# A change to a kernel

A Trainium2 kernel in raw Bass. Each change is traced through the code before it is run; then its result is given, and at the end why.

## The inputs

From the reference program:

~~~python
kernel_name = 'mk_decoder_postln_d4_seqx_r8_060aa7'
~~~

The reference program's inputs, by name, type and shape:

~~~text
x: float32 [32, 128, 128]
ctx_1024: float32 [32, 77, 128]
mask_SxS2_fk1: float32 [128, 77]
mask_BxSxS2_ik0: int32 [32, 128, 77]
L0_attn_Wq: float32 [128, 128]
L0_attn_Wk: float32 [128, 128]
L0_attn_Wv: float32 [128, 128]
L0_attn_Wo: float32 [128, 128]
L0_xattn_Wq1: float32 [8, 128, 16]
L0_xattn_Wk1: float32 [8, 128, 16]
L0_xattn_Wv1: float32 [8, 128, 16]
L0_xattn_Wo1: float32 [128, 128]
L0_xattn_Wq2: float32 [8, 128, 16]
L0_xattn_Wk2: float32 [8, 128, 16]
L0_xattn_Wv2: float32 [8, 128, 16]
L0_xattn_Wo2: float32 [128, 128]
L0_xattn_E1: float32 [64, 128]
L0_xattn_D1: float32 [128, 64]
L0_xattn_E2: float32 [64, 128]
L0_xattn_D2: float32 [128, 64]
L0_xattn_g1: float32 [128]
L0_xattn_b1: float32 [128]
L0_xattn_g2: float32 [128]
L0_xattn_b2: float32 [128]
L0_xattn_g3: float32 [128]
L0_xattn_b3: float32 [128]
L0_ffn_Wr: float32 [128, 32]
L0_ffn_br: float32 [32]
L0_ffn_Wg_s: float32 [128, 64]
L0_ffn_bg_s: float32 [64]
L0_ffn_Wu_s: float32 [128, 64]
L0_ffn_bu_s: float32 [64]
L0_ffn_Wd_s: float32 [64, 128]
L0_ffn_bd_s: float32 [128]
L0_ffn_Wg: float32 [32, 128, 64]
L0_ffn_bg: float32 [32, 64]
L0_ffn_Wu: float32 [32, 128, 64]
L0_ffn_bu: float32 [32, 64]
L0_ffn_Wd: float32 [32, 64, 128]
L0_ffn_bd: float32 [32, 128]
L1_attn_w_q: float32 [16, 128, 64]
L1_attn_w_k: float32 [16, 128, 64]
L1_attn_w_v: float32 [16, 128, 64]
L1_attn_w_o: float32 [1024, 128]
L1_xattn_Wq: float32 [128, 128]
L1_xattn_bq: float32 [128]
L1_xattn_Wk: float32 [128, 128]
L1_xattn_bk: float32 [128]
L1_xattn_Wv: float32 [128, 128]
L1_xattn_bv: float32 [128]
L1_xattn_Wo: float32 [128, 128]
L1_xattn_bo: float32 [128]
L1_ffn_w1_w: float32 [512, 128]
L1_ffn_w1_s: float32 [512]
L1_ffn_w2_w: float32 [512, 128]
L1_ffn_w2_s: float32 [512]
L1_ffn_h1_w: float32 [512, 512]
L1_ffn_h1_s: float32 [512]
L1_ffn_h2_w: float32 [512, 512]
L1_ffn_h2_s: float32 [512]
L1_ffn_w3_w: float32 [128, 512]
L1_ffn_w3_s: float32 [128]
L2_attn_Wq: float32 [128, 128]
L2_attn_bq: float32 [128]
L2_attn_Wk: float32 [128, 128]
L2_attn_bk: float32 [128]
L2_attn_Wv: float32 [128, 128]
L2_attn_bv: float32 [128]
L2_attn_Wp: float32 [128, 128]
L2_attn_bp: float32 [128]
L2_xattn_Wq: float32 [128, 128]
L2_xattn_bq: float32 [128]
L2_xattn_Wk: float32 [128, 128]
L2_xattn_bk: float32 [128]
L2_xattn_Wv: float32 [128, 128]
L2_xattn_bv: float32 [128]
L2_xattn_Wo: float32 [128, 128]
L2_xattn_bo: float32 [128]
L2_ffn_gate_W: float32 [8, 128]
L2_ffn_w1_e: float32 [8, 128, 512]
L2_ffn_w3_e: float32 [8, 128, 512]
L2_ffn_w2_e: float32 [8, 512, 128]
L2_ffn_w1_s: float32 [8, 128, 64]
L2_ffn_w3_s: float32 [8, 128, 64]
L2_ffn_w2_s: float32 [8, 64, 128]
L3_attn_Wq: float32 [128, 128]
L3_attn_bq: float32 [128]
L3_attn_Wk: float32 [128, 128]
L3_attn_bk: float32 [128]
L3_attn_Wv: float32 [128, 128]
L3_attn_bv: float32 [128]
L3_attn_Wo: float32 [128, 128]
L3_attn_bo: float32 [128]
L3_attn_rel_emb: float32 [511, 8]
L3_xattn_Wq: float32 [128, 128]
L3_xattn_Wk: float32 [128, 128]
L3_xattn_Wv: float32 [128, 128]
L3_xattn_Wo: float32 [128, 128]
L3_ffn_integration_weight: float32 [128]
L3_ffn_mu: float32 [128]
L3_ffn_router_w1: float32 [128, 32]
L3_ffn_router_b1: float32 [32]
L3_ffn_router_w2: float32 [32, 8]
L3_ffn_router_b2: float32 [8]
L3_ffn_halt_w1: float32 [128, 32]
L3_ffn_halt_b1: float32 [32]
L3_ffn_halt_w2: float32 [32, 1]
L3_ffn_halt_b2: float32 [1]
L3_ffn_expert_w1: float32 [8, 256, 64]
L3_ffn_expert_b1: float32 [8, 64]
L3_ffn_expert_w2: float32 [8, 64, 384]
L3_ffn_expert_b2: float32 [8, 384]
L3_ffn_shared_w1: float32 [256, 64]
L3_ffn_shared_b1: float32 [64]
L3_ffn_shared_w2: float32 [64, 384]
L3_ffn_shared_b2: float32 [384]
L3_ffn_shared_weight: float32 []
L3_ffn_refine_w1: float32 [128, 256]
L3_ffn_refine_b1: float32 [256]
L3_ffn_refine_w2: float32 [256, 128]
L3_ffn_refine_b2: float32 [128]
~~~

## The kernel

This version passes the check below. Parts that the changes do not touch are left out, as marked.

~~~python
from contextlib import ExitStack
import numpy as np
import concourse.bass as bass
from concourse import mybir
F32 = mybir.dt.float32
BF16 = mybir.dt.bfloat16
I32 = mybir.dt.int32
U32 = mybir.dt.uint32
ALU = mybir.AluOpType
ACT = mybir.ActivationFunctionType
AX = mybir.AxisListType
ENG = mybir.EngineType
P = 128
NB = 4
NG = 2
G = range(NG)
T = NB * P
# ... lines 18 to 21 left out
L0A, L0X, L0F, L1A, L1X, L1F, L2A, L2X, L2F, L3A, L3X, L3F = range(12)
LN_KEYS = [L0A, "x1", "x2", "x3", L0X, L0F, L1A, L1X, L1F, L2A, L2X, L2F, L3A, L3X, L3F]
SUB_KEYS = [k for k in LN_KEYS if k != L0X]
XT_KEYS = ["in"] + [k for k in LN_KEYS if k not in ("x3", L3F)]
class Signal:
    def __init__(self, sem, events):
        self.sem = sem
# ... lines 29 to 31 left out
def build(nc, dram, cols, out, steps):
    ctx = ExitStack()
    with ctx:
        def sb(name, shape, dt=F32):
            return ctx.enter_context(nc.sbuf_tensor(name, shape, dt))
        ps = ctx.enter_context(nc.psum_tensor("ps", [P, 8, T], F32))
        sems = []
        def signal(name, events):
            s = ctx.enter_context(nc.semaphore(name))
            sems.append(s)
            return Signal(s, events)
# ... lines 43 to 47 left out
        xT = [sb(f"xT{g}", [P, T]) for g in G]
# ... lines 49 to 56 left out
        const = sb("const", [P, cols["const"]["_width"]])
# ... lines 58 to 60 left out
        w_first = [sb(f"w_{L}", [P, cols[L]["_width"]]) for L in (L0A, L0X)]
        w_even = sb("w_even", [P, max(cols[L]["_width"] for L in range(2, 12, 2))])
        w_odd = sb("w_odd", [P, max(cols[L]["_width"] for L in range(3, 12, 2))])
        ARENA = [10240, 11600]
        arena = [sb(f"arena{k}", [P, ARENA[k]]) for k in range(2)]
        def W(L, name, rows=P):
            o, r, c = cols[L][name]
            t = w_first[L] if L in (L0A, L0X) else (w_even if L % 2 == 0 else w_odd)
            return t[0:r, o:o + c]
        def C(name):
            o, r, c = cols["const"][name]
            return const[0:r, o:o + c]
        ident = C("ident")
        class Carve:
            def __init__(self, k, base=None, start=0):
                self.t, self.o = (arena[k] if base is None else base), start
            def take(self, n, rows=P):
                a = self.t[0:rows, self.o:self.o + n]
                self.o += n
                assert self.o <= self.t.shape[1], self.o
                return a
# ... lines 82 to 88 left out
        y_ready = signal("moments_ready", pairs(LN_KEYS))
        sub_read = signal("sublayer_result_read", pairs(SUB_KEYS))
        rstd_ready = signal("rstd_ready", pairs(LN_KEYS))
        res_ready = signal("residual_ready", pairs(["x1", "x2", "x3", L1X, L2A, L2X, L3A]))
        sub_ready = signal("sublayer_result", pairs(SUB_KEYS))
        xT_psum = signal("transposed_state", pairs(XT_KEYS))
        xT_ready = signal("xT_ready", pairs(XT_KEYS))
# ... lines 96 to 101 stand in the diff
            else:
                pe.wait_ge(x_ready.sem, x_ready[key, g])
            for b in range(NB):
                mm = nc.tensor.transpose(ps[:, 6 + g, b * P:(b + 1) * P], src_of(key)[g][:, b, :], ident)
            mm.then_inc(xT_psum.sem, 1)
        def src_of(key):
            return y_tok if key in ("x1", "x2") else x_tok
        def act_copy_state(act, key, g, out, **kw):
            act.wait_ge(xT_psum.sem, xT_psum[key, g])
            nc.scalar.activation(out, bank(6 + g), ACT.Identity, **kw).then_inc(xT_ready.sem, 1)
# ... lines 112 to 141 left out
        def pool_rstd(pool, key, g):
            pool.wait_ge(y_ready.sem, y_ready[key, g])
            nc.gpsimd.tensor_scalar(rstd_e[g][:, :], mean_var[g][:, :, 1], EPS, None, ALU.add)
            nc.gpsimd.drain()
            nc.gpsimd.tensor_tensor(rstd[g][:, :], rstd_e[g][:, :], minus_half[:, :], ALU.pow)\
                .then_inc(rstd_ready.sem, 1)
        def pool_add_bias(pool, key, before, g, row):
            pool.wait_ge(xT_psum.sem, xT_psum[before, g])
            for b in range(NB):
# ... lines 151 to 244 stand in the diff
            for r in range(4):
                d = dst[g][0:keys, :, r, :].rearrange("p b (q r e) -> p b q r e", q=4, r=4)
# ... lines 247 to 316 stand in the diff
        x_max = [c.take(16) for _ in range(2)]
        x_A = c.take(P)
        x_QT = c.take(P)
        x_BT = [c.take(8 * P).rearrange("p (s m) -> p s m", s=8) for _ in range(2)]
        x_M = [c.take(P) for _ in range(2)]
        x_h = [c.take(T) for g in G]
# ... lines 323 to 345 left out
        def pe_l0x(pe):
# ... lines 347 to 349 left out
            def project(n, j):
                g, b = divmod(j, NB)
                if b == 0:
                    if n == 0:
                        pe_turn_state(pe, L0A, g)
                    key = L0A if n == 0 else "x1"
                    if n == 1:
                        pe_turn_state(pe, "x1", g)
                    pe.wait_ge(xT_ready.sem, xT_ready[key, g])
                if (n, j) >= (0, 2):
                    m = 8 * n + j - 2
                    pe.wait_ge(x_shift.sem, m + 1)
                    pe.wait_ge(x_vs.sem, m + 1)
                cs = slice(b * P, (b + 1) * P)
                if n == 0:
                    mm = nc.tensor.matmul(ps[:, j % 2, 0:3 * P], xT[g][:, cs], W(L0X, "qkv0"), start=True, stop=True)
                else:
                    nc.tensor.matmul(ps[:, j % 2, 0:P], x_yT[g][:, cs], W(L0X, "qkv1")[:, 0:P], start=True, stop=True)
                    if j == 0:
                        pe.wait_ge(ctx_loaded.sem, 32)
                    mm = nc.tensor.matmul(ps[0:KC, j % 2, P:3 * P], ctxT[:, j * KC:(j + 1) * KC],
                                          W(L0X, "qkv1")[:, P:3 * P], start=True, stop=True)
                mm.then_inc(x_qkv.sem, 1)
            def kv(n, j):
# ... lines 374 to 380 left out
                nc.tensor.transpose(ps[:, 5, 0:P], x_D[j % 2][:, 0:P], ident).then_inc(x_ab.sem, 1)
            def heads(n, j):
                pe.wait_ge(x_Am.sem, x_Am[n, j])
                pe.wait_ge(x_qc.sem, x_qc[n, j])
                if (n, j) > (0, 0):
                    pe.wait_ge(x_bm.sem, x_bm[n, j] - 1)
                nc.tensor.matmul(ps[:, 3, 0:P], x_A, x_QT, start=True, stop=True).then_inc(x_bt.sem, 1)
# ... lines 388 to 396 left out
            def hidden(g):
                pe_turn_state(pe, "x2", g)
                pe.wait_ge(xT_ready.sem, xT_ready["x2", g])
# ... lines 400 to 409 left out
            for i in range(len(order) + 3):
                if i < len(order):
                    project(*order[i])
                if 0 <= i - 1 < len(order):
                    kv(*order[i - 1])
                if 0 <= i - 2 < len(order):
                    heads(*order[i - 2])
# ... lines 417 to 423 left out
        def act_l0x(act):
            act.wait_ge(x_fold.sem, 1)
            nc.scalar.activation(x_M[0], ps[:, 4, 0:P], ACT.Copy)
            nc.scalar.activation(x_M[1], ps[:, 4, P:2 * P], ACT.Copy, scale=0.5).then_inc(x_M_ready.sem, 1)
            order = [(n, j) for n in range(2) for j in range(8)]
            for i in range(len(order) + 1):
                if i < len(order):
                    n, j = order[i]
                    g, b = divmod(j, NB)
                    if b == 0 and n == 0:
                        act_copy_state(act, L0A, g, xT[g][:, :])
                    if b == 0 and n == 1:
                        act_copy_state(act, "x1", g, x_yT[g], scale=W(L0X, "g1c"), bias=W(L0X, "b1c"))
# ... lines 437 to 439 left out
                    nc.scalar.activation(x_V[j % 2], ps[:, j % 2, 2 * P:3 * P], ACT.Copy).then_inc(x_vs.sem, 1)
                    nc.scalar.activation(x_D[j % 2], x_D[j % 2], ACT.Exp, scale=0.5).then_inc(x_exp.sem, 1)
                if i >= 1:
                    n, j = order[i - 1]
                    act.wait_ge(x_ab.sem, x_ab[n, j])
                    if i >= 2:
                        act.wait_ge(x_bt.sem, i - 1)
                    nc.scalar.activation(x_QT, ps[:, 5, 0:P], ACT.Copy).then_inc(x_qc.sem, 1)
            for g in G:
# ... lines 449 to 456 stand in the diff
                if (n, j) >= (0, 2):
                    dve.wait_ge(x_ab.sem, x_ab[n, j] - 2)
                d = x_D[j % 2].rearrange("p (h e) -> p h e", e=16)
                s = ps[:, j % 2, 0:2 * P].rearrange("p (h e) -> p h e", e=16)
                m = x_max[j % 2]
                if n == 0:
                    early = C("early").rearrange("p (o e) -> p o e", o=1).to_broadcast([P, 8, 16])
                    nc.vector.tensor_tensor(d[:, 0:8, :], s[:, 0:8, :], early, ALU.add)
                    nc.vector.drain()
                    nc.vector.tensor_reduce(m[:, 0:8], d[:, 0:8, :], AX.X, ALU.max)
                    nc.vector.tensor_reduce(m[:, 8:16], s[:, 8:16, :], AX.X, ALU.max)
                    nc.vector.drain()
                    nc.vector.tensor_tensor(d[:, 0:8, :], d[:, 0:8, :], bcast(m[:, 0:8], 16), ALU.subtract)
                    i = nc.vector.tensor_tensor(d[:, 8:16, :], s[:, 8:16, :], bcast(m[:, 8:16], 16), ALU.subtract)
                else:
                    nc.vector.tensor_reduce(m, s, AX.X, ALU.max)
                    nc.vector.drain()
                    i = nc.vector.tensor_tensor(d, s, bcast(m, 16), ALU.subtract)
                i.then_inc(x_shift.sem, 1)
            def soft(n, j):
# ... lines 477 to 479 left out
                nc.vector.tensor_reduce(m, d, AX.X, ALU.add)
                nc.vector.drain()
                nc.vector.reciprocal(m, m)
                nc.vector.drain()
                nc.vector.tensor_tensor(d, d, bcast(m, 16), ALU.mult).then_inc(x_sm.sem, 1)
            def blocks(n, j):
# ... lines 486 to 488 left out
                nc.vector.tensor_tensor(x_A, ps[:, 2, 0:P], C("block16"), ALU.mult).then_inc(x_Am.sem, 1)
            def spread(n, j):
# ... lines 491 to 493 left out
                src = ps[:, 3, 0:P].rearrange("p (o m s) -> p o m s", o=1, s=8).to_broadcast([P, 8, 16, 8])
# ... lines 495 to 591 left out
        def pe_l0f(pe):
            def route(g):
                pe_turn_state(pe, L0X, g)
                pe.wait_ge(xT_ready.sem, xT_ready[L0X, g])
# ... lines 596 to 636 left out
            pe.wait_ge(w_loaded[L0F].sem, 16)
# ... lines 638 to 654 left out
        def act_l0f(act):
            def affinity(g):
                act.wait_ge(f_bias.sem, f_bias[g])
                nc.scalar.activation(f_rep[g], f_lg[g], ACT.Tanh, scale=0.5).then_inc(f_tanh.sem, 1)
# ... lines 659 to 681 left out
        def copy_result(act, g):
            act.wait_ge(f_acc.sem, f_acc[g])
            nc.scalar.activation(f_sT[g], bank(6 + g), ACT.Identity, bias=W(L0F, "bds")).then_inc(f_copied.sem, 1)
        def dve_l0f(dve):
# ... lines 686 to 712 left out
            dve.wait_ge(w_loaded[L0F].sem, 16)
# ... lines 714 to 772 left out
        def pe_l1a(pe):
            pe.wait_ge(w_loaded[L1A].sem, 16)
            def values(g):
                for b in range(NB):
                    if g and b == 0:
                        pe.wait_ge(b_zc.sem, b_zc[7])
                        pe.wait_ge(b_qkc.sem, b_qkc[10, "k"])
                    if b:
                        pe.wait_ge(b_va.sem, b_va[g, b - 1])
                        pe.wait_ge(b_vd.sem, b_vd[g, b - 1])
                    for k in range(2):
                        mm = nc.tensor.matmul(bank(4 + k), xT[g][:, b * P:(b + 1) * P],
                                              W(L1A, "Wv")[:, T * k:T * k + T], start=True, stop=True)
                    mm.then_inc(b_vp.sem, 1)
            def project(i):
                g, c = BU[i]
                if i == 0 or i == 11:
                    pe.wait_ge(b_va.sem, b_va[g if i else 0, NB - 1])
                    pe.wait_ge(b_vd.sem, b_vd[g if i else 0, NB - 1])
                if i >= 4:
                    pe.wait_ge(b_zc.sem, b_zc[i - 4])
                nc.tensor.matmul(bank(4), W(L1A, "Wq")[:, c * P:(c + 1) * P], xT[g][:, :], start=True, stop=True)\
                    .then_inc(b_qk.sem, 1)
                if i >= 1:
                    pe.wait_ge(b_qkc.sem, b_qkc[i - 1, "k"])
                nc.tensor.matmul(bank(5), W(L1A, "Wk")[:, c * P:(c + 1) * P], xT[g][:, :], start=True, stop=True)\
                    .then_inc(b_qk.sem, 1)
            def scores(i):
                pe.wait_ge(b_qkc.sem, b_qkc[i, "k"])
                if i:
                    pe.wait_ge(b_sub.sem, b_sub[i - 1])
                for b in range(NB):
                    for h in range(2):
                        cs = slice(b * P, (b + 1) * P)
                        mm = nc.tensor.matmul(ps[:, h, cs],
                                              b_q[i % 2][64 * h:64 * h + 64, cs], b_k[i % 2][64 * h:64 * h + 64, cs],
                                              start=True, stop=True, tile_position=(64 * h, 0))
                mm.then_inc(b_sc.sem, 1)
            def turn(i):
# ... lines 812 to 818 left out
            def heads(i):
                g, c = BU[i]
                pe.wait_ge(b_ea.sem, b_ea[i])
                pe.wait_ge(b_ed.sem, b_ed[i])
                if i + 3 < NU:
                    pe.wait_ge(b_qkc.sem, b_qkc[i + 3, "q"])
                elif i:
                    pe.wait_ge(b_zc.sem, b_zc[i - 1])
                for b in range(NB):
                    for h in range(2):
                        mm = nc.tensor.matmul(ps[64 * h:64 * h + 64, 4, b * P:(b + 1) * P],
                                              b_V[:, b, c * P + 64 * h:c * P + 64 * h + 64], b_PT[:, 4 * h + b, :],
                                              start=True, stop=True, tile_position=(0, 64 * h))
                mm.then_inc(b_zp.sem, 1)
# ... lines 833 to 835 left out
                nc.tensor.matmul(bank(6 + g), W(L1A, "Wo")[:, c * P:(c + 1) * P], b_z[i % 2],
                                 start=(c == 0), stop=(c == 7)).then_inc(b_acc.sem, 1)
            pe_turn_state(pe, L0F, 0)
            pe.wait_ge(xT_ready.sem, xT_ready[L0F, 0])
            values(0)
            project(0)
            for i in range(NU + 5):
# ... lines 843 to 848 left out
                if i == 5:
                    pe_turn_state(pe, L0F, 1)
                    pe.wait_ge(xT_ready.sem, xT_ready[L0F, 1])
# ... lines 852 to 862 left out
        def act_l1a(act):
            def project(i):
                act.wait_ge(b_qk.sem, b_qk[i, "q"])
                if i >= 2:
                    act.wait_ge(b_sc.sem, b_sc[i - 2])
                nc.scalar.activation(b_q[i % 2], bank(4), ACT.Copy).then_inc(b_qkc.sem, 1)
                act.wait_ge(b_qk.sem, b_qk[i, "k"])
                nc.scalar.activation(b_k[i % 2], bank(5), ACT.Copy).then_inc(b_qkc.sem, 1)
            def values(g):
                for b in range(NB):
                    act.wait_ge(b_vp.sem, b_vp[g, b])
                    nc.scalar.activation(b_V[:, b, 0:T], bank(4), ACT.Copy).then_inc(b_va.sem, 1)
            def result(g):
                act.wait_ge(b_acc.sem, b_acc[8 * g + 7])
                nc.scalar.activation(b_sub_T[g], bank(6 + g), ACT.Copy).then_inc(b_copied.sem, 1)
# ... lines 878 to 880 left out
            for i in range(NU + 5):
                if i < NU:
                    act.wait_ge(b_sub.sem, b_sub[i])
                    nc.scalar.activation(b_P[i % 3], b_P[i % 3], ACT.Exp, scale=0.125).then_inc(b_exp.sem, 1)
                if 0 <= i - 3 < NU:
# ... lines 886 to 888 left out
                    nc.scalar.activation(b_z[(i - 3) % 2], bank(4), ACT.Copy).then_inc(b_zc.sem, 1)
# ... lines 890 to 902 left out
        def dve_l1a(dve):
            def less_max(i):
# ... lines 905 to 910 left out
                nc.vector.tensor_tensor(b_P[i % 3], s, bcast(b_max[i % 2], P), ALU.subtract).then_inc(b_sub.sem, 1)
            def sums(i):
# ... lines 913 to 915 left out
                nc.vector.reciprocal(b_sum[i % 3], b_sum[i % 3]).then_inc(b_rs.sem, 1)
            def values(g):
                for b in range(NB):
                    dve.wait_ge(b_vp.sem, b_vp[g, b])
                    nc.vector.tensor_copy(b_V[:, b, T:2 * T], bank(5)).then_inc(b_vd.sem, 1)
# ... lines 921 to 935 left out
        def pool_l1a(pool):
            for i in range(NU):
                pool.wait_ge(b_rs.sem, b_rs[i])
                nc.gpsimd.tensor_tensor(b_P[i % 3], b_P[i % 3], bcast(b_sum[i % 3], P), ALU.mult).then_inc(b_nm.sem, 1)
# ... lines 940 to 1010 left out
                mm = nc.tensor.transpose(ps[0:nk, 4 + h // 4, (h % 4) * P:(h % 4 + 1) * P], m["P"][u % 3][:, h, :],
                                         ident)
            mm.then_inc(c_pt.sem, 1)
        def pe_heads(pe, L, u):
            m = CB[L]
            nk = m["nk"]
            j, half = divmod(u, 2)
# ... lines 1018 to 1023 left out
            for i in range(2):
                c0 = 32 * (2 * half + i)
# ... lines 1026 to 1036 left out
        def act_exp(act, L, u, scale):
            act.wait_ge(c_sub.sem, c_sub[L, u])
            p = CB[L]["P"][u % 3]
            nc.scalar.activation(p, p, ACT.Exp, scale=scale).then_inc(c_exp.sem, 1)
        def act_turned(act, L, u):
# ... lines 1042 to 1045 left out
            nc.scalar.activation(CB[L]["PT"][0:nk, 0:4, :], ps[0:nk, 4, :].rearrange("p (m q) -> p m q", m=4),
                                 ACT.Copy).then_inc(c_ea.sem, 1)
# ... lines 1048 to 1051 left out
        def dve_less_max(dve, L, u):
# ... lines 1053 to 1060 left out
            if L in (L2X, L3X):
                j = u // 2
                neg = m["neg"][:, j if L == L3X else 0, :].rearrange("p (r k) -> p r k", r=1).to_broadcast([P, 4, KC])
                scale = float(np.float32(8.0) ** np.float32(0.5 if L == L3X else -0.5))
# ... lines 1065 to 1077 left out
        def dve_sums(dve, L, u):
# ... lines 1079 to 1082 left out
            nc.vector.reciprocal(m["sum"][u % 3], m["sum"][u % 3]).then_inc(c_rs.sem, 1)
# ... lines 1084 to 1093 left out
            nc.gpsimd.tensor_tensor(m["P"][u % 3], m["P"][u % 3], bcast(m["sum"][u % 3], m["nk"]), ALU.mult)\
                .then_inc(c_nm.sem, 1)
        def pe_context(L):
            m = CB[L]
            def run(pe):
# ... lines 1099 to 1101 left out
                    nc.tensor.matmul(ps[:, g, 0:NB * KC], W(L, "Wk"), ctxT[:, cs], start=True, stop=True)
                    for b in range(NB):
                        k0 = (g * NB + b) * KC
                        mm = nc.tensor.matmul(ps[0:KC, 4 + g, b * P:(b + 1) * P], ctxT[:, k0:k0 + KC], W(L, "Wv"),
                                              start=True, stop=True)
                    mm.then_inc(c_kvp.sem, 1)
                def queries(g):
                    pe_turn_state(pe, PREV[L], g)
                    pe.wait_ge(xT_ready.sem, xT_ready[PREV[L], g])
                    nc.tensor.matmul(bank(6 + g), W(L, "Wq"), xT[g][:, :], start=True, stop=True)\
                        .then_inc(c_qp.sem, 1)
                def scores(u):
                    j, half = divmod(u, 2)
                    g, b = divmod(j, NB)
                    if u == 0:
                        pe.wait_ge(c_kc.sem, c_kc[L, 1])
                        pe.wait_ge(c_vc.sem, c_vc[L, 1])
                    if u % 8 == 0:
                        pe.wait_ge(c_qc.sem, c_qc[L, g])
                    if u >= 2:
                        pe.wait_ge(c_sub.sem, c_sub[L, u - 2])
                    for i in range(2):
                        r = 32 * (2 * half + i)
                        mm = nc.tensor.matmul(ps[:, 2 * (u % 2) + i, 0:4 * KC], m["q"][g][r:r + 32, b * P:(b + 1) * P],
                                              m["k"][g][r:r + 32, b, :, :], start=True, stop=True,
                                              tile_position=(r, 0))
                    mm.then_inc(c_sc.sem, 1)
# ... lines 1129 to 1143 left out
        def act_context(L):
            m = CB[L]
            scale = float(1.0 / np.sqrt(np.float32(8.0))) if L == L1X else 1.0
            def run(act):
                act.wait_ge(c_mask.sem, c_mask[L])
                for g in G:
# ... lines 1150 to 1157 left out
                    act_values(g, KC, m["v"], ps[0:KC, 4 + g, :]).then_inc(c_vc.sem, 1)
# ... lines 1159 to 1235 left out
        def pe_l1f(pe):
            pe.wait_ge(w_loaded[L1F].sem, 16)
            for i, (g, c) in enumerate(GC):
                if c == 0:
                    pe_turn_state(pe, L1X, g)
                    pe.wait_ge(xT_ready.sem, xT_ready[L1X, g])
# ... lines 1242 to 1269 left out
        def act_l1f(act):
            act.wait_ge(g_const.sem, 1)
            for i, (g, c) in enumerate(GC):
# ... lines 1273 to 1277 left out
                nc.scalar.activation(g_th[i % 2], bank(i % 2), ACT.Tanh, scale=g_s1h[:, c:c + 1]).then_inc(g_tanh.sem, 1)
# ... lines 1279 to 1283 left out
            for g in G:
                act.wait_ge(g_acc.sem, g_acc[g])
                nc.scalar.activation(g_sT[g], bank(6 + g), ACT.Identity, scale=W(L1F, "w3s")).then_inc(g_copied.sem, 1)
# ... lines 1287 to 1320 left out
        def pe_l2a(pe):
            pe.wait_ge(w_loaded[L2A].sem, 16)
            for g in G:
                pe_turn_state(pe, L1F, g)
                pe.wait_ge(xT_ready.sem, xT_ready[L1F, g])
                nc.tensor.matmul(bank(3 * g), W(L2A, "Wq"), xT[g][:, :], start=True, stop=True).then_inc(d_pr.sem, 1)
# ... lines 1327 to 1349 left out
        def act_l2a(act):
            for g in G:
                act_copy_state(act, L1F, g, xT[g][:, :])
            for g in G:
                for w, buf in (("q", d_e[g]), ("k", d_f[g])):
                    act.wait_ge(d_min.sem, d_min[w, g])
                    nc.scalar.activation(buf, buf, ACT.Exp).then_inc(d_exp.sem, 1)
            for g in G:
                act.wait_ge(d_op.sem, d_op[g])
                nc.scalar.activation(d_oT[g], bank(3 * g + 1), ACT.Copy).then_inc(d_oc.sem, 1)
        def dve_l2a(dve):
            dve.wait_ge(w_loaded[L2A].sem, 16)
            for g in G:
# ... lines 1363 to 1366 left out
                dve.wait_ge(d_pr.sem, d_pr["kv", g])
                kv = ps[:, 3 * g + 1:3 * g + 3, :].rearrange("p o (b n) -> p (o b) n", b=2)
# ... lines 1369 to 1435 left out
        def pe_l2f(pe):
            pe.wait_ge(w_loaded[L2F].sem, 16)
            def route(g):
                pe_turn_state(pe, L2X, g)
                pe.wait_ge(xT_ready.sem, xT_ready[L2X, g])
# ... lines 1441 to 1499 left out
        def act_l2f(act):
            def exps(g):
                act.wait_ge(e_sub.sem, e_sub[g])
                nc.scalar.activation(e_lg[g], e_lg[g], ACT.Exp).then_inc(e_exp.sem, 1)
            def weights(g):
                act.wait_ge(e_turn.sem, e_turn[g])
                nc.scalar.activation(e_wT3[g], bank(5)[0:24, 0:T // 2].bitcast(BF16), ACT.Copy).then_inc(e_wc.sem, 1)
            def result(g):
                act.wait_ge(e_down.sem, e_down[g, 35])
                nc.scalar.activation(e_sT[g], bank(6 + g), ACT.Copy).then_inc(e_copied.sem, 1)
# ... lines 1510 to 1526 left out
        def dve_l2f(dve):
            def less_max(g):
# ... lines 1529 to 1532 left out
                nc.vector.tensor_tensor(e_lg[g], lgp, bcast(e_m[g], 8), ALU.subtract).then_inc(e_sub.sem, 1)
# ... lines 1534 to 1590 left out
        def pe_l3a(pe):
            pe.wait_ge(w_loaded[L3A].sem, 16)
            for g in G:
                pe_turn_state(pe, L2F, g)
                pe.wait_ge(xT_ready.sem, xT_ready[L2F, g])
                nc.tensor.matmul(bank(6 + g), W(L3A, "Wq"), xT[g][:, :], start=True, stop=True).then_inc(c_qp.sem, 1)
                nc.tensor.matmul(bank(4 + g), W(L3A, "Wk"), xT[g][:, :], start=True, stop=True).then_inc(r_k.sem, 1)
# ... lines 1598 to 1600 left out
                    mm = nc.tensor.matmul(ps[:, 6 + g, b * P:(b + 1) * P], xT[g][:, b * P:(b + 1) * P], W(L3A, "Wv"),
                                          start=True, stop=True)
# ... lines 1603 to 1615 left out
            def scores(u):
                j, half = divmod(u, 2)
                g, b = divmod(j, NB)
                if u == 0:
                    pe.wait_ge(r_ea.sem, RB // 2)
                    pe.wait_ge(r_ed.sem, RB // 2)
                    pe.wait_ge(c_kc.sem, c_kc[L3A, 1])
                if u >= 2:
                    pe.wait_ge(c_sub.sem, c_sub[L3A, u - 2])
                for i in range(2):
                    out = bank(2 * (u % 2) + i)
                    for r in range(4):
                        nc.tensor.matmul(out[:, r * P:(r + 1) * P], R["S"][g][:, 16 * b + 8 * half + 4 * i + r, :], ident,
                                         is_transpose=True, start=(r == 0), stop=False, skip_group_check=True)
                    p = 32 * (2 * half + i)
                    mm = nc.tensor.matmul(out, R["q"][g][p:p + 32, b * P:(b + 1) * P], R["k"][g][p:p + 32, b, :, :],
                                          start=False, stop=True, tile_position=(p, 0), skip_group_check=True)
                mm.then_inc(c_sc.sem, 1)
# ... lines 1634 to 1648 left out
        def act_l3a(act):
# ... lines 1650 to 1658 left out
            for g in G:
                act.wait_ge(r_v.sem, r_v[g])
                act.wait_ge(c_zero.sem, c_zero[L3A, g])
                act_values(g, P, R["v"], bank(6 + g)).then_inc(c_vc.sem, 1)
# ... lines 1663 to 1676 left out
        def dve_l3a(dve):
# ... lines 1678 to 1686 left out
            def spread(c):
# ... lines 1688 to 1691 left out
                nc.vector.tensor_tensor(R["Q"][c % 2], q.rearrange("p t (b o) -> p t b o", o=1)
                                        .to_broadcast([P, 16, NG * NB, 16]), msk, ALU.mult).then_inc(r_q.sem, 1)
# ... lines 1694 to 1784 left out
        def pe_l3f(pe):
# ... lines 1786 to 1867 left out
            for g in G:
# ... lines 1869 to 1871 left out
                pe.wait_ge(xT_ready.sem, xT_ready[L3X, g])
# ... lines 1873 to 1905 left out
        def act_l3f(act):
            def take(item, out, rows=P, f=ACT.Copy, **kw):
                act.wait_ge(i_staged.sem, i_staged[item])
                nc.scalar.activation(out, bank(staged_bank(item))[0:rows, :], f, **kw).then_inc(i_taken.sem, 1)
# ... lines 1910 to 1941 left out
            for g in G:
                act.wait_ge(i_less.sem, i_less[g])
                nc.scalar.activation(i_lg[g], i_lg[g], ACT.Exp).then_inc(i_exp.sem, 1)
# ... lines 1945 to 1948 left out
            for g in G:
                for k in range(3):
                    act.wait_ge(i_staged.sem, i_staged["turned", g, k])
                    nc.scalar.activation(i_sT[g][k], bank(staged_bank(("turned", g, k)))[0:24, 0:T // 2].bitcast(BF16),
                                         ACT.Copy).then_inc(i_taken.sem, 1)
# ... lines 1954 to 1972 left out
        def dve_l3f(dve):
# ... lines 1974 to 1982 left out
            nc.vector.tensor_scalar(i_b2f, i_b2[:, 0, :], C("res4")[0:24, 0:1], None, ALU.mult)
            nc.vector.drain()
            nc.vector.scalar_tensor_tensor(out=i_b2f, in0=i_b2[:, 1, :], scalar=C("res4")[0:24, 1:2], in1=i_b2f,
                                           op0=ALU.mult, op1=ALU.add)
            nc.vector.drain()
            nc.vector.scalar_tensor_tensor(out=i_b2x, in0=i_b2[:, 2, :], scalar=C("res4")[0:24, 2:3], in1=i_b2f,
                                           op0=ALU.mult, op1=ALU.add)
            nc.vector.drain()
            def less_max(g):
# ... lines 1992 to 1997 left out
                nc.vector.tensor_tensor(i_lg[g], i_lg[g], bcast(i_m[g], 8), ALU.subtract).then_inc(i_less.sem, 1)
# ... lines 1999 to 2144 left out
        with nc.Fori(0, steps) as step:
            with nc.Block() as block:
                @block.sync
                def _(sp):
# ... lines 2149 to 2158 left out
                    for L in range(2, last):
# ... lines 2160 to 2164 left out
                        sp.dma_start(t[:, 0:cols[L]["_width"]], dram[f"w{L}"]).then_inc(w_loaded[L].sem, 16)
# ... lines 2166 to 2170 left out
                    sp.wait_ge(stored.sem, 16 * NG)
# ... lines 2172 to 2189 left out
def arrange(inp):
    f = {k: np.asarray(v) for k, v in inp.items()}
    packs = {}
    def fold(name, a):
        return a
    def T_(n):
        return f[n].T
    def col(a):
        return a.reshape(-1, 1)
    def rows(a, n=P):
        return np.broadcast_to(a.reshape(1, -1), (n, a.size))
    def heads(n):
        return f[n].transpose(1, 0, 2).reshape(P, -1)
    def spread(n):
        w = f[n].T.reshape(8, 16, P).transpose(1, 0, 2).reshape(16, 8 * P)
        return np.concatenate([w] * 8, axis=0)
    eye = np.eye(P, dtype=np.float32)
    p = np.arange(P)
    packs["const"] = [
        ("ident", eye),
        ("res4", (((p // 8) % 4)[:, None] == np.arange(4)[None, :]).astype(np.float32)),
        ("causal", (p[:, None] <= p[None, :]).astype(np.float32)),
        ("block16", (p[:, None] // 16 == p[None, :] // 16).astype(np.float32)),
        ("block8", (p[:, None] // 8 == p[None, :] // 8).astype(np.float32)),
        ("head16", (p[:, None] // 16 == np.arange(8)[None, :]).astype(np.float32)),
        ("head8", (p[:, None] // 8 == np.arange(16)[None, :]).astype(np.float32)),
# ... lines 2216 to 2222 stand in the diff
        ("Wo0", spread("L0_xattn_Wo1")), ("Wo1", spread("L0_xattn_Wo2")),
        ("E1", f["L0_xattn_E1"]), ("D1", T_("L0_xattn_D1")), ("E2", f["L0_xattn_E2"]), ("D2", T_("L0_xattn_D2")),
        *[(f"{v}{k}", rows(f[f"L0_xattn_{v}{k}"])) for k in (1, 2, 3) for v in "gb"],
        *[(f"{v}{k}c", col(f[f"L0_xattn_{v}{k}"])) for k in (1, 2) for v in "gb"],
    ]
    def experts(n):
        return f[n].transpose(1, 0, 2).reshape(P, -1)
    packs[2] = [
# ... lines 2231 to 2236 left out
        ("bd", np.concatenate([f["L0_ffn_bd"]] * 3, 0)),
    ]
    packs[3] = [("Wq", experts("L1_attn_w_q")), ("Wk", experts("L1_attn_w_k")), ("Wv", experts("L1_attn_w_v")),
                ("Wo", f["L1_attn_w_o"].reshape(8, P, P).transpose(1, 0, 2).reshape(P, -1))]
    packs[4] = [(w, T_(f"L1_xattn_{w}")) for w in ("Wq", "Wk", "Wv", "Wo")] + \
               [(b, col(f[f"L1_xattn_{b}"])) for b in ("bq", "bk", "bv")] + [("bo", rows(f["L1_xattn_bo"]))]
    def chunks(n):
        w = f[n].T
        return w.reshape(-1, P, w.shape[1]).transpose(1, 0, 2).reshape(P, -1)
    def scale(n):
        return f[n].reshape(-1, P).T
    packs[5] = [("w1", chunks("L1_ffn_w1_w")), ("w2", chunks("L1_ffn_w2_w")), ("h1", chunks("L1_ffn_h1_w")),
                ("h2", chunks("L1_ffn_h2_w")), ("w3", chunks("L1_ffn_w3_w")),
                *[(f"{n}s", scale(f"L1_ffn_{n}_s")) for n in ("w1", "w2", "h1", "h2", "w3")]]
    packs[6] = [("Wq", f["L2_attn_Wq"]), ("Wkv", np.concatenate([f["L2_attn_Wk"], f["L2_attn_Wv"]], 1)),
                ("Wo", f["L2_attn_Wp"]), ("bq", col(f["L2_attn_bq"])),
                ("bkv", np.concatenate([rows(f["L2_attn_bk"]), rows(f["L2_attn_bv"])], 1)),
                ("bo", rows(f["L2_attn_bp"]))]
    packs[7] = [(w, f[f"L2_xattn_{w}"]) for w in ("Wq", "Wk", "Wv", "Wo")] + \
# ... lines 2256 to 2260 left out
    packs[8] = [("gate", T_("L2_ffn_gate_W")), ("w1", experts("L2_ffn_w1_e")), ("w3", experts("L2_ffn_w3_e")),
                ("w2", down("L2_ffn_w2_e")), ("w1s", experts("L2_ffn_w1_s")), ("w3s", experts("L2_ffn_w3_s")),
                ("w2s", down("L2_ffn_w2_s"))]
    packs[9] = [(w, T_(f"L3_attn_{w}")) for w in ("Wq", "Wk", "Wv", "Wo")] + \
               [(b, col(f[f"L3_attn_{b}"])) for b in ("bq", "bk", "bv")] + \
               [("bo", rows(f["L3_attn_bo"])), ("rel", np.concatenate([f["L3_attn_rel_emb"].T] * 16, 0))]
    packs[10] = [(w, T_(f"L3_xattn_{w}")) for w in ("Wq", "Wk", "Wv", "Wo")]
# ... lines 2268 to 2270 left out
    packs[11] = [
        ("iw", col(f["L3_ffn_integration_weight"])), ("mu", col(f["L3_ffn_mu"])),
        ("rw1", f["L3_ffn_router_w1"]), ("rb1", col(f["L3_ffn_router_b1"])),
        ("rw2", f["L3_ffn_router_w2"]), ("rb2", rows(f["L3_ffn_router_b2"])),
        ("hw1", f["L3_ffn_halt_w1"]), ("hb1", col(f["L3_ffn_halt_b1"])),
        ("hw2", np.broadcast_to(f["L3_ffn_halt_w2"], (32, P))), ("hb2", rows(f["L3_ffn_halt_b2"])),
# ... lines 2277 to 2285 left out
    arrays, cols = {}, {}
# ... lines 2287 to 2294 left out
        cols[key] = where
# ... lines 2296 to 2303 left out
def kernel(**inputs):
    import concourse.bacc as bacc
    from concourse.bass_utils import run_bass_kernel_spmd
    arrays, cols = arrange(inputs)
# ... lines 2308 to 2315 left out
~~~

## The check

Each version is built for the chip and then run in the instruction-level simulator with its race detector on. The run must end, and the outputs must be finite and agree with the reference within bounds. A version can fail by a data race, a semaphore race, a deadlock, NaN or inf, wrong values, a read of memory that it has not written, or a refusal by the build. The simulator fills memory that was never written with NaN and refuses most reads of bytes that still belong to an earlier tile.

## Change 1, to the kernel above

~~~diff
--- before.py
+++ after.py
@@ -96,6 +96,8 @@
         layer_done = signal("sublayer_products_done", list(range(12)))
         def bank(k):
             return ps[:, k, :]
+        def bcast(a, n):
+            return a.rearrange("p (m o) -> p m o", o=1).to_broadcast([a.shape[0], a.shape[1], n])
         def pe_turn_state(pe, key, g):
             if key == "in":
                 pe.wait_ge(x_loaded.sem, 16 * NG)
@@ -151,94 +153,66 @@
                 i = nc.gpsimd.tensor_tensor(x_tok[g][:, b, :], x_tok[g][:, b, :], row, ALU.add)
             i.then_inc(res_ready.sem, 1)
         c = Carve(0)
-        a_q4 = [c.take(NB * 4 * P).rearrange("p (b r t) -> p b r t", b=NB, r=4) for g in G]
-        a_q = [c.take(T) for g in G]
-        a_k = [c.take(T) for g in G]
-        spare = Carve(0, w_even, cols[L0F]["_width"])
-        a_v = [spare.take(NB * 4 * P).rearrange("p (b r d) -> p b r d", b=NB, r=4) for g in G]
-        a_kt = c.take(T)
-        a_den = c.take(T)
-        a_S = [c.take(8 * P).rearrange("p (h t) -> p h t", h=8) for _ in range(2)]
-        a_oT = a_q
-        a_rT = [a_den, a_den]
-        a_zero = signal("a_zeroed", list(G))
-        a_proj = signal("a_projected", [(w, g) for g in G for w in "qkv"])
-        a_min = signal("a_min", [(w, g) for g in G for w in "qk"])
-        a_exp = signal("a_exp", [(w, g) for g in G for w in "qk"])
-        a_feat = signal("a_features", [(w, g) for g in G for w in "qk"])
-        a_vs = signal("a_values", list(G))
-        a_den_pe = signal("a_den_products", [(w, g) for g in G for w in ("turn", "cum", "den")])
-        a_kc = signal("a_k_tokens", list(G))
-        a_z = signal("a_qk_sums", list(G))
-        a_rd = signal("a_denominator", list(G))
-        a_sc = signal("a_scores", list(range(16)))
-        a_msk = signal("a_masked", list(range(16)))
-        a_pv = signal("a_heads", list(range(16)))
-        a_on = signal("a_normed", list(G))
+        a_ex = [c.take(2 * P) for _ in range(2)]
+        a_re = [c.take(2 * P) for _ in range(2)]
+        a_v = [c.take(P) for _ in range(2)]
+        a_f = [c.take(2 * P) for _ in range(2)]
+        a_kv = [c.take(8 * P) for _ in range(2)]
+        a_pr = [c.take(8 * P) for _ in range(2)]
+        a_kq = [c.take(P) for _ in range(2)]
+        a_num = [c.take(P) for _ in range(2)]
+        a_den = [c.take(16) for _ in range(2)]
+        a_o = [c.take(T).rearrange("p (b d) -> p b d", b=NB) for g in G]
+        a_oT = [c.take(T) for g in G]
+        SEQ = range(NG * NB)
+        a_proj = signal("a_projected", SEQ)
+        a_elu = signal("a_elu_parts", SEQ)
+        a_feat = signal("a_features", SEQ)
+        a_outer = signal("a_keys_values", SEQ)
+        a_cum = signal("a_summed_over_tokens", SEQ)
+        a_mul = signal("a_times_query", SEQ)
+        a_on = signal("a_heads", SEQ)
+        a_turn = signal("a_heads_turned", list(G))
+        a_oc = signal("a_heads_copied", list(G))
         def pe_l0a(pe):
-            for g in G:
-                pe_turn_state(pe, "in", g)
-            for g in G:
-                pe.wait_ge(xT_ready.sem, xT_ready["in", g])
-                nc.tensor.matmul(bank(3 * g), W(L0A, "Wq"), xT[g][:, :], start=True, stop=True).then_inc(a_proj.sem, 1)
-                nc.tensor.matmul(bank(3 * g + 1), W(L0A, "Wk"), xT[g][:, :], start=True, stop=True).then_inc(a_proj.sem, 1)
-                for b in range(NB):
-                    mm = nc.tensor.matmul(ps[:, 3 * g + 2, b * P:(b + 1) * P], xT[g][:, b * P:(b + 1) * P],
-                                          W(L0A, "Wv"), start=True, stop=True)
-                mm.then_inc(a_proj.sem, 1)
-            pe.wait_ge(a_feat.sem, 4)
-            pe.wait_ge(a_vs.sem, 2)
-            def denominators(g):
-                if g:
-                    pe.wait_ge(a_rd.sem, a_rd[0])
-                for b in range(NB):
-                    mm = nc.tensor.transpose(ps[:, 4, b * P:(b + 1) * P], a_k[g][:, b * P:(b + 1) * P], ident)
-                mm.then_inc(a_den_pe.sem, 1)
-                pe.wait_ge(a_kc.sem, a_kc[g])
-                for b in range(NB):
-                    mm = nc.tensor.matmul(ps[:, 5, b * P:(b + 1) * P], a_kt[:, b * P:(b + 1) * P], C("causal"),
+            def project(j):
+                g, b = divmod(j, NB)
+                if b == 0:
+                    pe.wait_ge(xT_ready.sem, xT_ready["in", g])
+                if j >= 2:
+                    pe.wait_ge(a_mul.sem, a_mul[j - 2])
+                nc.tensor.matmul(ps[:, j % 2, 0:3 * P], xT[g][:, b * P:(b + 1) * P], W(L0A, "Wqkv"),
+                                 start=True, stop=True).then_inc(a_proj.sem, 1)
+            def cumulate(j):
+                pe.wait_ge(a_outer.sem, a_outer[j])
+                if j >= 2:
+                    pe.wait_ge(a_mul.sem, a_mul[j - 2])
+                nc.tensor.matmul(ps[:, j % 2, 3 * P:4 * P], C("causal"), a_f[j % 2][:, P:2 * P], start=True, stop=True)
+                for k in range(2):
+                    mm = nc.tensor.matmul(bank(2 + 2 * (j % 2) + k), C("causal"), a_kv[j % 2][:, k * T:(k + 1) * T],
                                           start=True, stop=True)
-                mm.then_inc(a_den_pe.sem, 1)
-                pe.wait_ge(a_z.sem, a_z[g])
-                nc.tensor.matmul(bank(4), C("block8"), a_den, start=True, stop=True).then_inc(a_den_pe.sem, 1)
-            def scores(u):
-                j, half = divmod(u, 2)
-                g, b = divmod(j, NB)
-                if u >= 2:
-                    pe.wait_ge(a_msk.sem, a_msk[u - 2])
-                for i in range(2):
-                    r = 32 * (2 * half + i)
-                    mm = nc.tensor.matmul(bank(2 * (u % 2) + i), a_k[g][r:r + 32, b * P:(b + 1) * P],
-                                          a_q4[g][r:r + 32, b, :, :], start=True, stop=True,
-                                          tile_position=(r, 0))
-                mm.then_inc(a_sc.sem, 1)
-            def values(u):
-                j, half = divmod(u, 2)
-                g, b = divmod(j, NB)
-                pe.wait_ge(a_msk.sem, a_msk[u])
-                for i in range(2):
-                    c0 = 32 * (2 * half + i)
-                    for r in range(4):
-                        mm = nc.tensor.matmul(ps[c0:c0 + 32, 6 + g, b * P:(b + 1) * P],
-                                              a_v[g][:, b, r, c0:c0 + 32], a_S[u % 2][:, 4 * i + r, :],
-                                              start=(r == 0), stop=(r == 3), tile_position=(0, c0))
-                mm.then_inc(a_pv.sem, 1)
-            def project(g):
-                pe.wait_ge(a_on.sem, a_on[g])
+                mm.then_inc(a_cum.sem, 1)
+            def project_heads(g):
+                pe.wait_ge(a_on.sem, a_on[NB * g + NB - 1])
+                for b in range(NB):
+                    mm = nc.tensor.transpose(ps[:, 6 + g, b * P:(b + 1) * P], a_o[g][:, b, :], ident)
+                mm.then_inc(a_turn.sem, 1)
+                pe.wait_ge(a_oc.sem, a_oc[g])
                 for b in range(NB):
                     mm = nc.tensor.matmul(ps[:, 6 + g, b * P:(b + 1) * P], a_oT[g][:, b * P:(b + 1) * P],
                                           W(L0A, "Wo"), start=True, stop=True)
                 mm.then_inc(sub_ready.sem, 1)
-            scores(0)
-            for u in range(16):
-                if u + 1 < 16:
-                    scores(u + 1)
-                values(u)
-                if u in (1, 9):
-                    denominators(u // 9)
-                if u == 10:
-                    project(0)
+            for g in G:
+                pe_turn_state(pe, "in", g)
+            project(0)
             project(1)
+            for j in SEQ:
+                cumulate(j)
+                if j + 2 in SEQ:
+                    project(j + 2)
+                if j == 5:
+                    project_heads(0)
+            project_heads(1)
             nc.tensor.drain().then_inc(layer_done.sem, 1)
         def act_values(g, keys, dst, src):
             v = src.rearrange("p (b q r e) -> p b q r e", b=NB, q=4, r=4)
@@ -247,70 +221,72 @@
                 i = nc.scalar.activation(d[:, :, :, r, :], v[:, :, :, r, :], ACT.Copy)
             return i
         def act_l0a(act):
+            def elu_parts(j):
+                act.wait_ge(a_proj.sem, a_proj[j])
+                if j >= 2:
+                    act.wait_ge(a_outer.sem, a_outer[j - 2])
+                nc.scalar.activation(a_ex[j % 2], ps[:, j % 2, 0:2 * P], ACT.Relu, scale=-1.0)
+                nc.scalar.activation(a_re[j % 2], ps[:, j % 2, 0:2 * P], ACT.Relu)
+                nc.scalar.activation(a_v[j % 2], ps[:, j % 2, 2 * P:3 * P], ACT.Copy)
+                nc.scalar.drain()
+                nc.scalar.activation(a_ex[j % 2], a_ex[j % 2], ACT.Exp, scale=-1.0).then_inc(a_elu.sem, 1)
             for g in G:
                 act_copy_state(act, "in", g, xT[g][:, :])
-            for g in G:
-                for n, (w, buf) in enumerate((("q", a_q[g]), ("k", a_k[g]))):
-                    act.wait_ge(a_min.sem, a_min[w, g])
-                    nc.scalar.activation(buf, buf, ACT.Exp).then_inc(a_exp.sem, 1)
-                act.wait_ge(a_proj.sem, a_proj["v", g])
-                act.wait_ge(a_zero.sem, a_zero[g])
-                act_values(g, P, a_v, bank(3 * g + 2)).then_inc(a_vs.sem, 1)
-            for g in G:
-                act.wait_ge(a_den_pe.sem, a_den_pe["turn", g])
-                nc.scalar.activation(a_kt, bank(4), ACT.Copy).then_inc(a_kc.sem, 1)
+            for j in SEQ:
+                elu_parts(j)
+                if j == 7:
+                    act.wait_ge(a_turn.sem, a_turn[0])
+                    nc.scalar.activation(a_oT[0], bank(6), ACT.Copy).then_inc(a_oc.sem, 1)
+            act.wait_ge(a_turn.sem, a_turn[1])
+            nc.scalar.activation(a_oT[1], bank(7), ACT.Copy).then_inc(a_oc.sem, 1)
         def dve_l0a(dve):
-            for g in G:
-                for n, (w, buf) in enumerate((("q", a_q[g]), ("k", a_k[g]))):
-                    dve.wait_ge(a_proj.sem, a_proj[w, g])
-                    nc.vector.tensor_scalar(buf, bank(3 * g + n), 0.0, None, ALU.min).then_inc(a_min.sem, 1)
-            for g in G:
-                for n, (w, buf) in enumerate((("q", a_q[g]), ("k", a_k[g]))):
-                    dve.wait_ge(a_exp.sem, a_exp[w, g])
-                    i = nc.vector.scalar_tensor_tensor(out=buf, in0=bank(3 * g + n), scalar=0.0, in1=buf,
-                                                       op0=ALU.max, op1=ALU.add)
-                    if w == "q":
-                        nc.vector.drain()
-                        for r in range(4):
-                            i = nc.vector.tensor_scalar(a_q4[g][:, :, r, :],
-                                                        buf.rearrange("p (b t) -> p b t", b=NB),
-                                                        C("res4")[:, r:r + 1], None, ALU.mult)
-                    i.then_inc(a_feat.sem, 1)
-            def den_sum(g):
-                dve.wait_ge(a_den_pe.sem, a_den_pe["cum", g])
-                nc.vector.tensor_tensor(a_den, bank(5), a_q[g], ALU.mult).then_inc(a_z.sem, 1)
-            def den_inverse(g):
-                dve.wait_ge(a_den_pe.sem, a_den_pe["den", g])
-                nc.vector.tensor_scalar(a_rT[g], bank(4), 1e-8, None, ALU.add)
-                nc.vector.drain()
-                nc.vector.reciprocal(a_rT[g], a_rT[g]).then_inc(a_rd.sem, 1)
-            def norm(g):
-                dve.wait_ge(a_pv.sem, a_pv[8 * g + 7])
-                nc.vector.drain()
-                nc.vector.tensor_tensor(a_oT[g], bank(6 + g), a_rT[g], ALU.mult).then_inc(a_on.sem, 1)
-            for u in range(16):
-                dve.wait_ge(a_sc.sem, a_sc[u])
-                if u >= 2:
-                    dve.wait_ge(a_pv.sem, a_pv[u - 2])
-                s = ps[:, 2 * (u % 2):2 * (u % 2) + 2, :].rearrange("p k (r t) -> p (k r) t", t=P)
-                nc.vector.tensor_tensor(a_S[u % 2], s,
-                                        C("causal").rearrange("p (o t) -> p o t", o=1).to_broadcast([P, 8, P]),
-                                        ALU.mult).then_inc(a_msk.sem, 1)
-                if u in (2, 10):
-                    den_sum(u // 10)
-                if u in (3, 11):
-                    den_inverse(u // 11)
-                if u == 8:
-                    norm(0)
-                if u == 11:
+            def features(j):
+                dve.wait_ge(a_elu.sem, a_elu[j])
+                if j >= 2:
+                    dve.wait_ge(a_cum.sem, a_cum[j - 2])
+                nc.vector.tensor_tensor(a_f[j % 2], a_ex[j % 2], a_re[j % 2], ALU.add).then_inc(a_feat.sem, 1)
+            def heads(j):
+                g, b = divmod(j, NB)
+                u = j % 2
+                q = a_f[u][:, 0:P]
+                dve.wait_ge(a_cum.sem, a_cum[j])
+                kv = ps[:, 2 + 2 * u:4 + 2 * u, :].rearrange("p k (h e d) -> p (k h) e d", e=8, d=8)
+                qb = q.rearrange("p (h o d) -> p h o d", o=1, d=8).to_broadcast([P, 16, 8, 8])
+                nc.vector.tensor_tensor(a_kq[u], ps[:, u, 3 * P:4 * P], q, ALU.mult)
+                nc.vector.tensor_tensor(a_pr[u].rearrange("p (h e d) -> p h e d", e=8, d=8), kv, qb, ALU.mult)\
+                    .then_inc(a_mul.sem, 1)
+                nc.vector.drain()
+                nc.vector.tensor_reduce(a_den[u], a_kq[u].rearrange("p (h d) -> p h d", d=8), AX.X, ALU.add)
+                nc.vector.tensor_reduce(a_num[u], a_pr[u].rearrange("p (n d) -> p n d", d=8), AX.X, ALU.add)
+                nc.vector.drain()
+                nc.vector.tensor_scalar(a_den[u], a_den[u], 1e-8, None, ALU.add)
+                nc.vector.drain()
+                nc.vector.reciprocal(a_den[u], a_den[u])
+                nc.vector.drain()
+                nc.vector.tensor_tensor(a_o[g][:, b, :].rearrange("p (h e) -> p h e", e=8),
+                                        a_num[u].rearrange("p (h e) -> p h e", e=8), bcast(a_den[u], 8), ALU.mult)\
+                    .then_inc(a_on.sem, 1)
+            features(0)
+            features(1)
+            for j in SEQ:
+                heads(j)
+                if j + 2 in SEQ:
+                    features(j + 2)
+                if j == 6:
                     dve_norm(dve, L0A, 0)
-            norm(1)
             dve_norm(dve, L0A, 1)
         def pool_l0a(pool):
-            for g in G:
-                nc.gpsimd.memset(a_v[g], 0.0).then_inc(a_zero.sem, 1)
-            for g in G:
-                pool_rstd(pool, L0A, g)
+            for j in SEQ:
+                pool.wait_ge(a_feat.sem, a_feat[j])
+                if j >= 2:
+                    pool.wait_ge(a_cum.sem, a_cum[j - 2])
+                k = a_f[j % 2][:, P:2 * P].rearrange("p (h o d) -> p h o d", o=1, d=8).to_broadcast([P, 16, 8, 8])
+                v = a_v[j % 2].rearrange("p (h e o) -> p h e o", e=8, o=1).to_broadcast([P, 16, 8, 8])
+                nc.gpsimd.tensor_tensor(a_kv[j % 2].rearrange("p (h e d) -> p h e d", e=8, d=8), k, v, ALU.mult)\
+                    .then_inc(a_outer.sem, 1)
+                if j == 7:
+                    pool_rstd(pool, L0A, 0)
+            pool_rstd(pool, L0A, 1)
         c = Carve(1)
         x_D = [c.take(2 * P) for _ in range(2)]
         x_V = [c.take(P) for _ in range(2)]
@@ -449,8 +425,6 @@
                 act_copy_state(act, "x2", g, x_yT[g], scale=W(L0X, "g2c"), bias=W(L0X, "b2c"))
                 act.wait_ge(x_hp.sem, x_hp[g])
                 nc.scalar.activation(x_th[g], bank(4 + g), ACT.Tanh, scale=0.5).then_inc(x_tn.sem, 1)
-        def bcast(a, n):
-            return a.rearrange("p (m o) -> p m o", o=1).to_broadcast([a.shape[0], a.shape[1], n])
         def dve_l0x(dve):
             def shift(n, j):
                 dve.wait_ge(x_qkv.sem, x_qkv[n, j])
@@ -2216,7 +2190,7 @@
         ("early", np.where(np.arange(16)[None, :] <= p[:, None], 0.0, -1e30).astype(np.float32)),
         ("iota8", np.broadcast_to(np.arange(8, dtype=np.float32)[None, :], (P, 8))),
     ]
-    packs[0] = [("Wq", T_("L0_attn_Wq")), ("Wk", T_("L0_attn_Wk")), ("Wv", T_("L0_attn_Wv")), ("Wo", T_("L0_attn_Wo"))]
+    packs[0] = [("Wqkv", np.concatenate([T_("L0_attn_Wq"), T_("L0_attn_Wk"), T_("L0_attn_Wv")], 1)), ("Wo", T_("L0_attn_Wo"))]
     packs[1] = [
         ("qkv0", np.concatenate([heads("L0_xattn_Wq1"), heads("L0_xattn_Wk1"), heads("L0_xattn_Wv1")], 1)),
         ("qkv1", np.concatenate([heads("L0_xattn_Wq2"), heads("L0_xattn_Wk2"), heads("L0_xattn_Wv2")], 1)),
~~~

### Trace

1. Hunks in order.
 - `bcast` moves up beside `bank`.
 - L0A buffers: `a_q4`, `a_k`, the `spare` carve in `w_even` and others go. In arena 0 come pairs `a_ex, a_re, a_v, a_f, a_kv, a_pr, a_kq, a_num, a_den`, plus `a_o`, `a_oT`. Nine signals replace twelve.
 - PE: `project` and `cumulate` on banks 0-5, `project_heads` on banks 6/7.
 - ACT: `elu_parts`, then two `a_oT` copies.
 - DVE: `features`, `heads`; `dve_norm` for group 0 moves to j == 6.
 - Pool: outer product k by v; memsets gone; `pool_rstd` for group 0 moves to j == 7.
 - The old `bcast` is deleted. `packs[0]` joins Wq, Wk, Wv into `Wqkv`.

2. Names and space. `bcast` is defined before the layers that use it. Arena 0: 512+512+256+512+2048+2048+256+256+32+1024+1024 = 8480 columns, under 10240. `Wqkv` is 384 wide and takes the columns of three 128-wide weights. The former `a_v` beside the L0F weights disappears, so that overlap question goes with it. The wait for L0A weights is in lines left out; the removed PE code printed none either, so PE reads `Wqkv` behind the same unseen guard.

3. Is the arithmetic the same? `Relu(scale=-1)` gives max(-x,0); `Exp(scale=-1)` makes exp(min(x,0)); adding `a_re` gives elu+1 for q and k. Pool forms column h*64+e*8+d = k[h,d]*v[h,e]. `matmul(…, C("causal"), a_kv…)` gives out[t] = sum over s of causal[s,t]*kv[s], with causal 1 for s <= t: a prefix sum. DVE multiplies by q[h,d] and reduces over d. The denominator is the prefix sum of k times q, reduced over d, plus 1e-8. That equals the former masked-score form with heads of 8 contiguous channels (`res4` used p//8). The features are positive, so the reciprocal is finite. `a_o` is [token, channel], its transpose is the stationary operand for `Wo`, and bank 6+g again gets token rows. Values agree.

4. Operand legality. `kv` takes banks 2+2u and 3+2u as [P,16,8,8]; k steps 512 and h steps 64, so they merge. `qb` has a zero step on e; each operand has three free dims. Both DVE products have one PSUM input and one SBUF input, inside the one-PSUM-input limit the Trainium skill gives for VectorE in its PSUM page. Pool's product touches only `a_f`, `a_v`, `a_kv`, all SBUF. Matmul outputs are 384, 128 or 512 fp32 columns within one bank. Legal.

5. Banks 0/1, shared by project and cumulate. Could `cumulate(j)` write columns 384:512 while ACT reads 0:384 of that bank? It waits `a_outer[j]`; Pool waited `a_feat[j]`; DVE waited `a_elu[j]`, which is put on the Exp after `nc.scalar.drain()`. So all three ACT reads are done. Trip j=0: proj 1, elu 1, feat 1, outer 1, cum 1, in that order. Can `project(2)` overwrite bank 0 while DVE still reads it? It waits `a_mul[0]`, on the `a_pr` product; the `a_kq` read of bank 0 is the instruction before it in VectorE's strict FIFO and has 128 elements against 1024. Its completion precedes. Each `start=True` is a complete group, so the clearing of written-bits across the bank loses no partial sum; data stays.

6. Banks 2-5: `cumulate(j)` for j >= 2 waits `a_mul[j - 2]`, whose reads are of the same pair. Middle trip j=4: banks 0, 2, 3, waits outer 5 and mul 3. Last j=7: banks 1, 4, 5, waits outer 8 and mul 6. No two engines share these banks at once.

7. SBUF reuse with period two.
 - `a_ex`, `a_re`, `a_v`: `elu_parts(j)` waits `a_outer[j-2]`, which follows features(j-2) and is Pool's own read of `a_v`. The in-place Exp has a drain before it.
 - `a_f`: features(j) waits `a_cum[j-2]`, after PE's and Pool's reads; DVE's own read of q in heads(j-2) comes earlier in the queue with drains between.
 - `a_kv`: Pool waits `a_cum[j-2]`.

 Does heads(j) read `a_f` stale, written by the same engine? Its wait on `a_cum[j]` runs back through outer[j] to feat[j], the completion of that write. Within heads, a drain stands between each dependent pair: products to reduces, reduce to add, add to reciprocal, reciprocal to final product.

8. Banks 6/7. `pe_turn_state` for "in" writes both; ACT copies them out. `project(0)` and `project(4)` wait `xT_ready` for groups 0 and 1, so both copies precede `project_heads`. There the transposes wait `a_on` at 4 or 8, ACT copies after `a_turn`, and PE rewrites the bank only after `a_oc[g]`. `dve_norm` follows `sub_ready`, presumably by its own wait, in lines left out and unchanged.

9. Deadlock around j=5..7. PE order is cumulate(5), project(7), project_heads(0). The last needs `a_oc[0]`, which ACT gives after elu_parts(7). That needs proj[7], already issued (mul[5] from heads(5)), and outer[5], met before cumulate(5). So it closes. DVE: heads(5), features(7), heads(6), dve_norm(0), heads(7). heads(6) needs cum[6], after project_heads(0), which waits only on ACT. If dve_norm(0) waits for rstd, Pool must finish outer(7) first; that needs feat[7], issued before heads(6), and cum[5]. Then `pool_rstd(0)` runs. PE's cumulate(7) needs outer[7] and mul[5]. Finally heads(7), a_on = 8, project_heads(1), ACT's second copy, dve_norm(1). No cycle.

10. Removed waits and the following layer. The old `project(1)` kept PE behind the DVE reads of bank 4. Now project_heads(1) waits `a_on` = 8, which comes after every DVE read of banks 0-5, so L0X's fold into bank 4 is safe on the queue. Each new semaphore has one incrementing engine, so no wait can be met by a different source.

11. Weighing. No fault followed from any place. The riskiest new access is PE's rewriting of banks 0/1 by `project(j + 2)` amid ACT and DVE reads; `pe.wait_ge(a_mul.sem, a_mul[j - 2])`, with the chain through `a_outer`, closes it. What remains is unseen: the body of `dve_norm` and how `Signal` takes a `range`. The forecast is a pass.

Verdict before the run: it passes the check (chance of passing: 86 in 100).

### Result

The version passed the check.

## Why change 1 passed

A near version deadlocked:

~~~text
DeadlockException: Deadlock detected!
simulate(): machine quiescent with 25 timeline(s) still parked — deadlock:
  Core 0: ACT waits for PE, PE waits for ACT.
  The program has branches, so an instruction said to be still to come may never run.
  Core 0: ACT is stuck at I-4625 (EventSemaphore, just before kernel.py:228): a_projected (Sem124) is 7 and must be >= 8. PE I-174 (Matmult, kernel.py:184) adds 1 on each pass of its loop, and PE is stuck in that loop at I-221; 7 more instructions would add to it.
[cut]
~~~

From that version to this one:

~~~diff
--- before.py
+++ after.py
@@ -209,8 +209,8 @@
             for j in SEQ:
                 cumulate(j)
+                if j + 2 in SEQ:
+                    project(j + 2)
                 if j == 5:
                     project_heads(0)
-                if j + 2 in SEQ:
-                    project(j + 2)
             project_heads(1)
             nc.tensor.drain().then_inc(layer_done.sem, 1)
~~~

The weak place is the PE loop around `if j == 5: project_heads(0)`. `project_heads(0)` blocks PE at `pe.wait_ge(a_oc.sem, a_oc[g])`. ACT performs that copy only under `if j == 7`, after `elu_parts(7)`, whose first line is `act.wait_ge(a_proj.sem, a_proj[j])`, a count of 8. PE is the only engine that raises `a_proj`, once per `project`.

In the passing order, `if j + 2 in SEQ: project(j + 2)` stands ahead. At j = 5, PE issues `project(7)`, the eighth and last, and only then enters `project_heads(0)`. `project(7)` needs `a_mul[5]`, from `heads(5)`, which waits for `cumulate(5)`, already issued, and stands in DVE's stream behind `features(6)`, whose `project(6)` and `cumulate(4)` are issued too. So ACT can finish `elu_parts(7)` and copy `a_oT[0]`.

The near version swaps the two. PE has issued `project(0)` to `project(6)`, seven increments, when it stops for `a_oc`. ACT then waits for an eighth. The message says so: ACT waits for PE and PE for ACT, with `a_projected (Sem124) is 7 and must be >= 8`. PE's wait is not named, but between `project(6)` and `project(7)` the wait for `a_oc[0]` is the only one in PE's stream on a signal that ACT raises.

The deciding rule comes from the code: each engine's stream runs in program order, so an increment placed behind a wait cannot feed that wait.

On a chip. No chip run of this version is shown, and a pass in the simulator leaves that open.

The trace in hindsight. The pass was reached for the right reason. Step 9 decided it: it placed `project(7)` before `project_heads(0)` and followed `a_oc[0]` back through `elu_parts(7)`.

Two false statements. Step 1: "Nine signals replace twelve"; the diff removes fourteen and adds nine. Step 9: project_heads(0) "waits only on ACT"; it also waits `a_on[3]`, a count of 4, from DVE. That is harmless, since `heads(3)` precedes `heads(5)` in DVE's stream.

Step 8 rested on a guess about `dve_norm` ("presumably by its own wait"), and step 2 on unseen guards for the L0A weights. The passing run settles both doubts, and how `Signal` takes a `range`, for the simulator only.

To carry over. When a software-pipelined loop gains a block that waits for another engine, list what that engine must consume before it answers, and check that every increment it needs from the blocked engine, directly or through a third engine, is issued earlier in the blocked engine's own stream.
